# Expert weight loading moved from the planning block to the sync queue of the expert block, interleaved with the row loads

A Trainium2 kernel in raw Bass, reviewed for correctness before it was run.

## The reference

~~~python
import numpy as np
import jax
import jax.numpy as jnp
def _softmax(x, axis=-1):
    return jax.nn.softmax(x, axis=axis)
def _gelu(x):
    return jax.nn.gelu(x, approximate=True)
def _silu(x):
    return jax.nn.silu(x)
def _sigmoid(x):
    return jax.nn.sigmoid(x)
def _layernorm(x, axis=-1, eps=1e-05):
    m = jnp.mean(x, axis=axis, keepdims=True)
    v = jnp.var(x, axis=axis, keepdims=True)
    return (x - m) / jnp.sqrt(v + eps)
def _scatter_add(tgt, idx, src, axis=0):
    return tgt.at[idx].add(src)
def _segment_sum(src, seg, n):
    return jax.ops.segment_sum(src, seg, n)
kernel_name = 'mk_seq_postln_d1_jaxref_r4_f63afd'
def setup_inputs(seed: int=0):
    np.random.seed(seed)
    _w = jnp.asarray
    def _L0_attn_setup():
        import jax, jax.numpy as jnp
        import numpy as np
        import math
        D = 512
        H = 16
        KV = 4
        DH = D // H
        REP = H // KV
        LAMBDA_INIT = 0.8 - 0.6 * math.exp(-0.3 * 0)
        ROPE_BASE = 10000.0
        EPS = 1e-05
        def _rope(x, cos, sin):
            x1, x2 = (x[..., ::2], x[..., 1::2])
            c = cos[None, None]
            s = sin[None, None]
            o1 = x1 * c - x2 * s
            o2 = x1 * s + x2 * c
            return jnp.stack([o1, o2], axis=-1).reshape(x.shape)
        def _forward(x, Wq, Wk, Wv, Wo, lambda_q1, lambda_k1, lambda_q2, lambda_k2, gn_w, gn_b):
            B, T, _ = x.shape
            q = (x @ Wq).reshape(B, T, H, 2 * DH).transpose(0, 2, 1, 3)
            k = (x @ Wk).reshape(B, T, KV, 2 * DH).transpose(0, 2, 1, 3)
            v = (x @ Wv).reshape(B, T, KV, 2 * DH).transpose(0, 2, 1, 3)
            q1, q2 = (q[..., :DH], q[..., DH:])
            k1, k2 = (k[..., :DH], k[..., DH:])
            inv = 1.0 / ROPE_BASE ** (jnp.arange(0, DH, 2, dtype=jnp.float32) / DH)
            freqs = jnp.arange(T, dtype=jnp.float32)[:, None] * inv[None, :]
            cos, sin = (jnp.cos(freqs), jnp.sin(freqs))
            q1, q2 = (_rope(q1, cos, sin), _rope(q2, cos, sin))
            k1, k2 = (_rope(k1, cos, sin), _rope(k2, cos, sin))
            k1 = jnp.repeat(k1, REP, axis=1)
            k2 = jnp.repeat(k2, REP, axis=1)
            v = jnp.repeat(v, REP, axis=1)
            mask = jnp.triu(jnp.full((T, T), -jnp.inf, dtype=x.dtype), k=1)[None, None]
            scale = 1.0 / math.sqrt(DH)
            s1 = jnp.einsum('bhtd,bhsd->bhts', q1, k1) * scale + mask
            s2 = jnp.einsum('bhtd,bhsd->bhts', q2, k2) * scale + mask
            a1 = jax.nn.softmax(s1, axis=-1)
            a2 = jax.nn.softmax(s2, axis=-1)
            lam = jnp.exp(jnp.sum(lambda_q1 * lambda_k1)) - jnp.exp(jnp.sum(lambda_q2 * lambda_k2)) + LAMBDA_INIT
            diff = a1 - lam * a2
            out = jnp.einsum('bhts,bhsd->bhtd', diff, v)
            out = out.transpose(0, 2, 1, 3)
            mean = jnp.mean(out, axis=(1, 3), keepdims=True)
            var = jnp.var(out, axis=(1, 3), keepdims=True)
            out = (out - mean) * jax.lax.rsqrt(var + EPS)
            out = out * gn_w.reshape(1, 1, H, 2 * DH) + gn_b.reshape(1, 1, H, 2 * DH)
            out = out.reshape(B, T, 2 * H * DH) * (1.0 - LAMBDA_INIT)
            return out @ Wo
        key = jax.random.key(seed)
        ks = jax.random.split(key, 12)
        B, T = (1, 512)
        s = 0.02
        return {'x': jax.random.normal(ks[0], (B, T, D), jnp.float32), 'Wq': jax.random.normal(ks[1], (D, 2 * H * DH), jnp.float32) * s, 'Wk': jax.random.normal(ks[2], (D, 2 * KV * DH), jnp.float32) * s, 'Wv': jax.random.normal(ks[3], (D, 2 * KV * DH), jnp.float32) * s, 'Wo': jax.random.normal(ks[4], (2 * H * DH, D), jnp.float32) * s, 'lambda_q1': jax.random.normal(ks[5], (DH,), jnp.float32) * 0.1, 'lambda_k1': jax.random.normal(ks[6], (DH,), jnp.float32) * 0.1, 'lambda_q2': jax.random.normal(ks[7], (DH,), jnp.float32) * 0.1, 'lambda_k2': jax.random.normal(ks[8], (DH,), jnp.float32) * 0.1, 'gn_w': jnp.ones((2 * H * DH,), jnp.float32), 'gn_b': jnp.zeros((2 * H * DH,), jnp.float32)}
    _L0_attn_in = _L0_attn_setup()
    def _L0_ffn_setup():
        import jax, jax.numpy as jnp
        import numpy as np
        B, S, H = (4, 512, 512)
        I = 352
        E = 8
        K = 2
        key = jax.random.key(seed)
        ks = jax.random.split(key, 5)
        sc_h = 1.0 / np.sqrt(H)
        sc_i = 1.0 / np.sqrt(I)
        return {'hidden_states': jax.random.normal(ks[0], (B, S, H), dtype=jnp.float32), 'gate_w': jax.random.normal(ks[1], (E, H), dtype=jnp.float32) * sc_h, 'w_gate': jax.random.normal(ks[2], (E, H, I), dtype=jnp.float32) * sc_h, 'w_up': jax.random.normal(ks[3], (E, H, I), dtype=jnp.float32) * sc_h, 'w_down': jax.random.normal(ks[4], (E, I, H), dtype=jnp.float32) * sc_i}
    _L0_ffn_in = _L0_ffn_setup()
    _d = {'L0_attn_x': _L0_attn_in['x'], 'L0_attn_Wq': _L0_attn_in['Wq'], 'L0_attn_Wk': _L0_attn_in['Wk'], 'L0_attn_Wv': _L0_attn_in['Wv'], 'L0_attn_Wo': _L0_attn_in['Wo'], 'L0_attn_lambda_q1': _L0_attn_in['lambda_q1'], 'L0_attn_lambda_k1': _L0_attn_in['lambda_k1'], 'L0_attn_lambda_q2': _L0_attn_in['lambda_q2'], 'L0_attn_lambda_k2': _L0_attn_in['lambda_k2'], 'L0_attn_gn_w': _L0_attn_in['gn_w'], 'L0_attn_gn_b': _L0_attn_in['gn_b'], 'L0_ffn_gate_w': _L0_ffn_in['gate_w'], 'L0_ffn_w_gate': _L0_ffn_in['w_gate'], 'L0_ffn_w_up': _L0_ffn_in['w_up'], 'L0_ffn_w_down': _L0_ffn_in['w_down']}
    _x0 = _d['L0_attn_x']
    _d['L0_attn_x'] = jax.random.normal(jax.random.fold_in(jax.random.key(seed), 1), (8, 512, 512), dtype=_x0.dtype)
    del _x0
    return _d
def reference(L0_attn_x, L0_attn_Wq, L0_attn_Wk, L0_attn_Wv, L0_attn_Wo, L0_attn_lambda_q1, L0_attn_lambda_k1, L0_attn_lambda_q2, L0_attn_lambda_k2, L0_attn_gn_w, L0_attn_gn_b, L0_ffn_gate_w, L0_ffn_w_gate, L0_ffn_w_up, L0_ffn_w_down):
    def _L0_attn_ref(x, Wq, Wk, Wv, Wo, lambda_q1, lambda_k1, lambda_q2, lambda_k2, gn_w, gn_b):
        import jax, jax.numpy as jnp
        import numpy as np
        import math
        D = 512
        H = 16
        KV = 4
        DH = D // H
        REP = H // KV
        LAMBDA_INIT = 0.8 - 0.6 * math.exp(-0.3 * 0)
        ROPE_BASE = 10000.0
        EPS = 1e-05
        def _rope(x, cos, sin):
            x1, x2 = (x[..., ::2], x[..., 1::2])
            c = cos[None, None]
            s = sin[None, None]
            o1 = x1 * c - x2 * s
            o2 = x1 * s + x2 * c
            return jnp.stack([o1, o2], axis=-1).reshape(x.shape)
        def _forward(x, Wq, Wk, Wv, Wo, lambda_q1, lambda_k1, lambda_q2, lambda_k2, gn_w, gn_b):
            B, T, _ = x.shape
            q = (x @ Wq).reshape(B, T, H, 2 * DH).transpose(0, 2, 1, 3)
            k = (x @ Wk).reshape(B, T, KV, 2 * DH).transpose(0, 2, 1, 3)
            v = (x @ Wv).reshape(B, T, KV, 2 * DH).transpose(0, 2, 1, 3)
            q1, q2 = (q[..., :DH], q[..., DH:])
            k1, k2 = (k[..., :DH], k[..., DH:])
            inv = 1.0 / ROPE_BASE ** (jnp.arange(0, DH, 2, dtype=jnp.float32) / DH)
            freqs = jnp.arange(T, dtype=jnp.float32)[:, None] * inv[None, :]
            cos, sin = (jnp.cos(freqs), jnp.sin(freqs))
            q1, q2 = (_rope(q1, cos, sin), _rope(q2, cos, sin))
            k1, k2 = (_rope(k1, cos, sin), _rope(k2, cos, sin))
            k1 = jnp.repeat(k1, REP, axis=1)
            k2 = jnp.repeat(k2, REP, axis=1)
            v = jnp.repeat(v, REP, axis=1)
            mask = jnp.triu(jnp.full((T, T), -jnp.inf, dtype=x.dtype), k=1)[None, None]
            scale = 1.0 / math.sqrt(DH)
            s1 = jnp.einsum('bhtd,bhsd->bhts', q1, k1) * scale + mask
            s2 = jnp.einsum('bhtd,bhsd->bhts', q2, k2) * scale + mask
            a1 = jax.nn.softmax(s1, axis=-1)
            a2 = jax.nn.softmax(s2, axis=-1)
            lam = jnp.exp(jnp.sum(lambda_q1 * lambda_k1)) - jnp.exp(jnp.sum(lambda_q2 * lambda_k2)) + LAMBDA_INIT
            diff = a1 - lam * a2
            out = jnp.einsum('bhts,bhsd->bhtd', diff, v)
            out = out.transpose(0, 2, 1, 3)
            mean = jnp.mean(out, axis=(1, 3), keepdims=True)
            var = jnp.var(out, axis=(1, 3), keepdims=True)
            out = (out - mean) * jax.lax.rsqrt(var + EPS)
            out = out * gn_w.reshape(1, 1, H, 2 * DH) + gn_b.reshape(1, 1, H, 2 * DH)
            out = out.reshape(B, T, 2 * H * DH) * (1.0 - LAMBDA_INIT)
            return out @ Wo
        return _forward(x, Wq, Wk, Wv, Wo, lambda_q1, lambda_k1, lambda_q2, lambda_k2, gn_w, gn_b)
    def _L0_ffn_ref(hidden_states, gate_w, w_gate, w_up, w_down):
        import jax, jax.numpy as jnp
        import numpy as np
        B, S, H = (4, 512, 512)
        I = 352
        E = 8
        K = 2
        b, s, h = hidden_states.shape
        x = hidden_states.reshape(-1, h)
        router_logits = x @ gate_w.T
        routing_weights = jax.nn.softmax(router_logits, axis=-1)
        topk_w, topk_i = jax.lax.top_k(routing_weights, K)
        topk_w = topk_w / jnp.sum(topk_w, axis=-1, keepdims=True)
        out = jnp.zeros_like(x)
        for e in range(w_gate.shape[0]):
            w_e = jnp.sum(jnp.where(topk_i == e, topk_w, 0.0), axis=-1)
            gated = jax.nn.silu(x @ w_gate[e]) * (x @ w_up[e])
            out = out + w_e[:, None] * (gated @ w_down[e])
        return out.reshape(b, s, h)
    x = L0_attn_x
    x = _layernorm(x + _L0_attn_ref(x, L0_attn_Wq, L0_attn_Wk, L0_attn_Wv, L0_attn_Wo, L0_attn_lambda_q1, L0_attn_lambda_k1, L0_attn_lambda_q2, L0_attn_lambda_k2, L0_attn_gn_w, L0_attn_gn_b), axis=-1)
    x = _layernorm(x + _L0_ffn_ref(x, L0_ffn_gate_w, L0_ffn_w_gate, L0_ffn_w_up, L0_ffn_w_down), axis=-1)
    return x
_drawn_inputs = setup_inputs
def setup_inputs(seed=0):
    import zlib
    import numpy as np
    out = dict(_drawn_inputs(seed))
    spreads = {'L0_attn_gn_w': (1.0, 0.2), 'L0_attn_gn_b': (0.0, 0.1)}
    factors = {'L0_attn_lambda_k1': 3.094, 'L0_attn_lambda_q2': 3.78, 'L0_attn_lambda_k2': 8.0}
    for name, (base, spread) in spreads.items():
        noise = np.random.default_rng([zlib.crc32(name.encode()), seed]).standard_normal(out[name].shape)
        drawn = base * np.exp(spread * noise) if base else spread * noise
        out[name] = jnp.asarray(drawn.astype(out[name].dtype))
    for name, factor in factors.items():
        out[name] = (out[name] * factor).astype(out[name].dtype)
    return out
~~~

## The kernel before

This version passed the check below.

Parts that the change does not touch are left out, as marked.

~~~python
from contextlib import ExitStack
import math
import numpy as np
import concourse.bass as bass
from concourse import mybir
F32 = mybir.dt.float32
F32R = mybir.dt.float32r
BF16 = mybir.dt.bfloat16
I32 = mybir.dt.int32
U32 = mybir.dt.uint32
ALU = mybir.AluOpType
ACT = mybir.ActivationFunctionType
AX = mybir.AxisListType.X
P = 128
B, T, D = 8, 512, 512
H, KV, DH = 16, 4, 32
HD = 2 * DH
RK = H // KV
NT = T // P
DC = D // P
FC = H * HD // P
CQ = RK * HD + 2 * HD
NG = 2 * RK + 2
E, TOPK, I = 8, 2, 352
N = B * T
R = N + P
MT = (TOPK * N + E * (P - 1)) // P + 1
MT += MT % 2
IC = [(o, min(P, I - o)) for o in range(0, I, P)]
EPS = 1e-5
LAMBDA_INIT = 0.8 - 0.6 * math.exp(-0.3 * 0)
NEG = -3.0e38
UNITS = [(0, (0, 1)), (0, (2, 3)), (1, (0, 1)), (1, (2, 3))] + [(i, (h,)) for i in (2, 3) for h in range(RK)]
NU = len(UNITS)
UB = NU * KV
assert UB % 6 == 0
LAG_T, LAG_V = 3, 4
PREP = {0: [("proj", 0)], 2: [("proj", 1)], 3: [("stack", 0)], 4: [("proj", 2)], 5: [("stack", 1)], 6: [("proj", 3)],
        7: [("stack", 2), ("stack", 3)], 8: [("stack", 4), ("stack", 5)], 9: [("stack", 6), ("stack", 7)],
        10: [("stack", 8)], 11: [("stack", 9)]}
PREP_ORDER = [x for s in sorted(PREP) for x in PREP[s]]
PREP_N = len(PREP_ORDER)
PREP_LEAD = 2 * NT + NG
TAIL_PE = {c + 3: [("ctxT", c)] for c in range(FC)}
# ... lines 45 to 52 left out
TAIL_PE[OP0 + 23] = [("xT", 3)]
TAIL_PE[OP0 + 24] = [("logits", 0)]
TAIL_PE[OP0 + 26] = [("rank", 0)]
TAIL_ORDER = [("ctxT", c) for c in range(FC)] + [("gn", 0)] + [("oproj", i) for i in range(NT)] \
    + [("xT", i) for i in range(NT)] + [("logits", 0), ("rank", 0)]
TAIL_N = len(TAIL_ORDER)
def layer_kernel(nc, x, xT_d, wqkv_d, wo_d, lam_d, gnw_d, gnb_d, gate_d, wg_d, wu_d, wd_d,
                 rope_cos_d, rope_sin_d, ident_d, identb_d, maskb_d, tri_d, avg_d, small_d, plan_d, out):
    x1_dram = nc.dram_tensor("x1_rows", [N, D], F32, kind="Internal").ap()
    xs_dram = nc.dram_tensor("expert_in_rows", [E * R, D], F32, kind="Internal").ap()
    ys_dram = nc.dram_tensor("expert_out_rows", [MT * P, D], F32, kind="Internal").ap()
    wsplit_dram = nc.dram_tensor("wqkv_split", [P, KV, DC, 2, CQ], F32, kind="Internal").ap()
    with ExitStack() as keep:
        def sbk(name, shape, dt=F32):
            return keep.enter_context(nc.sbuf_tensor(name, shape, dt))
        ident = sbk("ident", [P, P])
        ones = sbk("ones", [P, P])
        slots = sbk("slots", [P, N // P, TOPK], U32)
        wts = sbk("wts", [P, N // P, TOPK])
        msum = sbk("msum", [P, E])
        exp_tab = sbk("exp_tab", [1, MT], I32)
        row_tab = sbk("row_tab", [1, MT], I32)
        out_slots = sbk("out_slots", [P, N // P, TOPK], U32)
        attention_block(nc, x, xT_d, wqkv_d, wo_d, lam_d, gnw_d, gnb_d, gate_d, rope_cos_d, rope_sin_d,
                        ident_d, identb_d, maskb_d, tri_d, avg_d, small_d, x1_dram, xs_dram, wsplit_dram,
                        ident, ones, slots, wts, msum)
        with ExitStack() as weights:
            wgu = weights.enter_context(nc.sbuf_tensor("wgu", [P, E * DC * 2 * I], F32))
            wd = weights.enter_context(nc.sbuf_tensor("wd", [P, E * len(IC) * D], F32))
            ew_in = [weights.enter_context(nc.semaphore(f"expert_w_in{e}")) for e in range(E)]
            plan_block(nc, plan_d, wg_d, wu_d, wd_d, wgu, wd, ew_in, xs_dram, ones, msum, slots, out_slots,
                       exp_tab, row_tab)
            expert_block(nc, wgu, wd, ew_in, xs_dram, ys_dram, ident, exp_tab, row_tab)
        combine_block(nc, x1_dram, ys_dram, out_slots, wts, out)
def attention_block(nc, x, xT_d, wqkv_d, wo_d, lam_d, gnw_d, gnb_d, gate_d, rope_cos_d, rope_sin_d,
                    ident_d, identb_d, maskb_d, tri_d, avg_d, small_d, x1_dram, xs_dram, wsplit_dram,
                    ident, ones, slots, wts, msum):
    with ExitStack() as ctx:
        def sb(name, shape, dt=F32):
            return ctx.enter_context(nc.sbuf_tensor(name, shape, dt))
        def pb(name, shape, dt=F32):
            return ctx.enter_context(nc.psum_tensor(name, shape, dt))
        def sem(name):
            return ctx.enter_context(nc.semaphore(name))
        wqkv = [sb(f"wqkv{r}", [P, DC, 2, CQ], F32R) for r in range(2)]
        wo = sb("wo", [P, FC, D])
        gate = sb("gate", [P, DC, E])
        rcos = sb("rcos", [P, NT, 2, DH // 2])
        rsin = sb("rsin", [P, NT, 2, DH // 2])
        identb = sb("identb", [P, P], BF16)
        maskb = sb("maskb", [P, P], BF16)
        tri = sb("tri", [P, P])
        avg = sb("avg", [P, P])
        gnw = sb("gnw", [P, FC])
        gnb = sb("gnb", [P, FC])
        small = sb("small", [P, 2, NT, E])
        lam_in = sb("lam_in", [P, 4, DH])
        lam_pr = sb("lam_pr", [P, 2, DH])
        lam_s = sb("lam_s", [P, 2])
        lam_e = sb("lam_e", [P, 2])
        neg_lam = sb("neg_lam", [P, 1])
        eps_t = sb("eps_t", [P, 1])
        xh = sb("xh", [P, DC, T], F32R)
        xl = sb("xl", [P, DC, T], F32R)
        qkv = sb("qkv", [P, NT, CQ])
        ra = sb("ra", [P, NT, NG, DH // 2])
# ... lines 119 to 161 left out
        S = [pb(f"S{r}", [P, 1024]) for r in range(2)]
        PTp = pb("PTp", [P, 512])
        O = pb("O", [P, RK, HD])
# ... lines 165 to 213 left out
        NCONST = 13
        block = ctx.enter_context(nc.Block())
        waited = sem("waited")
        def apart(e):
            e.sem_inc(waited, 1)
        def at_least(e, s, v):
            if not isinstance(v, int) or v > 0:
                e.wait_ge(s, v)
        wraw = [w[:].rearrange("p a b -> p (a b)")[:, k * DC * CQ:(k + 1) * DC * CQ].rearrange("p (c f) -> p c f", c=DC)
                for w in (ctxn, ctxT) for k in range(2)]
        wparts = [w[:] for w in wqkv] + [
            w[:].rearrange("p a b -> p (a b)")[:, 0:DC * 2 * CQ].rearrange("p (c s f) -> p c s f", c=DC, s=2) for w in qT]
        def prep_count(b, kv, kind, j, last=False):
            n = PREP_ORDER.index((kind, j))
            less = sum(k == "proj" for k, _ in PREP_ORDER[:n]) if last and kv == KV - 2 else 0
            return PREP_LEAD + PREP_N * (b * KV + kv) + n + 1 - less
        def tail_count(b, *task):
            return b * TAIL_N + TAIL_ORDER.index(task) + 1
        ACT_TAIL = [("ctxT", c) for c in range(FC)] + [("xT", i) for i in range(NT)]
        DVE_TAIL = [("gn", 0)] + [("oproj", i) for i in range(NT)] + [("logits", 0), ("rank", 0)]
        def tail_bank_free(e, b, *task):
# ... lines 235 to 238 left out
            if before in ACT_TAIL:
                e.wait_ge(tail_act, b * len(ACT_TAIL) + ACT_TAIL.index(before) + 1)
            else:
                e.wait_ge(tail_dve, b * len(DVE_TAIL) + DVE_TAIL.index(before) + 1)
        def batches(eng, body, end):
            body(0, True, False)
            with eng.Fori(1, B - 1) as b:
                body(b, False, False)
            body(B - 1, False, True)
            end(B)
        def steps(b, first, last):
# ... lines 250 to 255 left out
        def preps(s, kv, last):
            for kind, j in PREP.get(s % NU, []):
                if last and (kv == KV - 1 or (kv == KV - 2 and kind == "proj")):
                    continue
                yield kind, j
        @block.sync
        def _(sp):
            sp.dma_start(x1[:], xT_d[:, 0]).then_inc(xT_in, 16)
            for kv in range(KV):
                sp.dma_start(wraw[kv], wqkv_d[:, :, kv, :]).then_inc(wraw_in, 16)
            for dst, src in ((ident[:], ident_d), (rcos[:], rope_cos_d),
                             (rsin[:], rope_sin_d), (lam_in[:], lam_d.unsqueeze(0).broadcast_to([P, 4, DH])),
                             (identb[:], identb_d), (maskb[:], maskb_d), (avg[:], avg_d), (tri[:], tri_d),
                             (gnw[:], gnw_d), (gnb[:], gnb_d), (small[:], small_d), (gate[:], gate_d),
                             (wo[:], wo_d)):
                sp.dma_start(dst, src).then_inc(consts_in, 16)
            sp.wait_ge(wl_ready, KV)
            for kv in range(KV):
                sp.dma_start(wsplit_dram[:, kv], wparts[kv].bitcast(F32)).then_inc(wsplit_stored, 16)
            def load_x(b):
                sp.dma_start(x1[:], x[b].rearrange("(i p) d -> p i d", p=P)).then_inc(x_in, 16)
            def store_x1(b):
                sp.wait_ge(x1_ready, NT * (b + 1))
                sp.dma_start(x1_dram[bass.ds(b * T, T), :].rearrange("(i p) d -> p i d", p=P), x1[:]) \
                  .then_inc(x1_stored, 16)
                sp.wait_ge(x1_stored, 16 * (b + 1))
                apart(sp)
                sp.wait_ge(scattered, 16 * NT * TOPK * (b + 1))
                apart(sp)
            def body(b, first, last):
                if not last:
                    sp.wait_ge(prep_full, prep_count(b, 1, "proj", NT - 1))
                    sp.dma_start(x1[:], xT_d[:, b + 1]).then_inc(xT_in, 16)
                    sp.wait_ge(xl_ready, b + 2)
                if not first:
                    load_x(b - 1)
# ... lines 292 to 298 left out
        def _(pool):
            ROPE_OPS = 12
# ... lines 301 to 362 left out
            def send(b):
                pool.wait_ge(slots_ready, b + 1)
                apart(pool)
                nc.gpsimd.tensor_copy(idx[:], slots[:, bass.ds(b * NT, NT), :]).then_inc(idx_copied, 1)
                pool.wait_ge(idx_copied, b + 1)
                pool.wait_ge(x1_ready, NT * (b + 1))
# ... lines 369 to 383 left out
        def _(pe):
# ... lines 385 to 448 left out
            def tail_task(b, task):
# ... lines 450 to 458 left out
                elif kind == "gn":
                    pe.wait_ge(st_ready, b + 1)
                    tail_bank_free(pe, b, *task)
                    nc.tensor.matmul(tail[:, 0:2 * FC], avg[:], st2[:].rearrange("p c s -> p (c s)"),
                                     start=True, stop=True).then_inc(tail_full, 1)
                elif kind == "oproj":
                    i, q = task[1], task[2]
# ... lines 466 to 641 left out
        def _(dve):
# ... lines 643 to 656 left out
            def maxes(s, u):
                i, heads = UNITS[s % NU]
                dve.wait_ge(scores_ready, u + 1)
                slot, w, k = (256 if i < 2 else 512), P * (i + 1), 2 * len(heads)
                v = S[s % 2][:, 0:k * slot].rearrange("p (k w) -> p k w", w=slot)[:, :, 0:w]
                nc.vector.tensor_reduce(neg_max[s % 3][:, 0:k], v, AX, ALU.max, negate=True).then_inc(max_ready, 1)
            def inverse_sums(sl, u):
                i, heads = UNITS[sl % NU]
                kv = sl // NU
                h0, nh = heads[0], len(heads)
                dve.wait_ge(exp_done, u + 1)
                L, Q = sums[kv % 2], rsum[kv % 2]
                nc.vector.reciprocal(Q[:, i, :, h0:h0 + nh], L[:, i, :, h0:h0 + nh]).then_inc(rsum_step, 1)
            def ratios(sl, u):
                i, heads = UNITS[sl % NU]
                kv = sl // NU
                h0, nh = heads[0], len(heads)
                L, Q, rr = sums[kv % 2], rsum[kv % 2], rho[kv % 2]
                dve.wait_ge(rsum_step, u + 1)
# ... lines 676 to 678 left out
            def mix(sl, u):
                i, heads = UNITS[sl % NU]
                rr = rho[sl // NU % 2]
                slot, w = (256 if i < 2 else 512), P * (i + 1)
                dve.wait_ge(rho_step, u + 1)
                at_least(dve, pT_full, u - 2)
                for a, h in enumerate(heads):
                    e1 = expd[sl % 3][:, 2 * a * slot:2 * a * slot + w]
                    e2 = expd[sl % 3][:, (2 * a + 1) * slot:(2 * a + 1) * slot + w]
# ... lines 688 to 702 left out
            LINKS = 21
# ... lines 704 to 707 left out
            def tail_work(b, what, j):
                if what == "bn":
                    dve.wait_ge(tail_act, b * len(ACT_TAIL) + j + 1)
                    ins = nc.vector.bn_stats(out=bn[:, j, :], in_=ctxT[:, j, :])
                    if j == FC - 1:
# ... lines 713 to 721 left out
                elif what == "gvar":
                    dve.wait_ge(tail_full, tail_count(b, "gn", 0))
                    ins = nc.vector.tensor_copy(gst[:].rearrange("p c s -> p (c s)"), tail[:, 0:2 * FC])
                    ins.then_inc(tail_dve, 1)
                    dve.wait_ge(tail_dve, b * len(DVE_TAIL) + 1)
                    link(b, nc.vector.tensor_tensor(gvar[:], gst[:, :, 0], gst[:, :, 0], ALU.mult))
                    nc.vector.tensor_tensor(gvar[:], gst[:, :, 1], gvar[:], ALU.subtract).then_inc(gvar_ready, 1)
# ... lines 729 to 741 left out
                elif what == "resid":
# ... lines 743 to 745 left out
                    nc.vector.tensor_tensor(x1[:, j, :], tail[:], x1[:, j, :], ALU.add).then_inc(tail_dve, 1)
                    dve.wait_ge(tail_dve, b * len(DVE_TAIL) + DVE_TAIL.index(("oproj", j)) + 1)
                    link(b, nc.vector.bn_stats(out=bx[:, j, :], in_=x1[:, j, :]))
                    apart(dve)
# ... lines 750 to 758 left out
                elif what == "route":
                    dve.wait_ge(tail_full, tail_count(b, "logits", 0))
                    nc.vector.tensor_copy(lg[:].rearrange("p i e -> p (i e)"), tail[:, 0:NT * E]).then_inc(tail_dve, 1)
                    dve.wait_ge(tail_dve, b * len(DVE_TAIL) + DVE_TAIL.index(("logits", 0)) + 1)
                    apart(dve)
                    for i in range(NT):
# ... lines 765 to 776 left out
                    nc.vector.tensor_tensor(member[:], pick[:, 0], pick[:, 1], ALU.add).then_inc(member_ready, 1)
                elif what == "slots":
                    dve.wait_ge(tail_full, tail_count(b, "rank", 0))
                    nc.vector.tensor_tensor(rank[:].rearrange("p i e -> p (i e)"), tail[:, 0:NT * E],
                                            small[:, 1].rearrange("p i e -> p (i e)"), ALU.add).then_inc(tail_dve, 1)
                    dve.wait_ge(tail_dve, b * len(DVE_TAIL) + DVE_TAIL.index(("rank", 0)) + 1)
                    for k in range(TOPK):
                        nc.vector.tensor_tensor(pr[:, k], rank[:], pick[:, k], ALU.mult)
                    link(b, nc.vector.tensor_reduce(msum_t[:], member[:].rearrange("p i e -> p e i"), AX, ALU.add))
                    nc.vector.tensor_tensor(msum[:], msum[:], msum_t[:], ALU.add)
                    here = bass.ds(b * NT, NT)
                    link(b, nc.vector.tensor_reduce(slotf[:].rearrange("p k i -> p (k i)"),
                                                    pr[:].rearrange("p k i e -> p (k i) e"), AX, ALU.add))
                    nc.vector.tensor_copy(slots[:, here, :], slotf[:].rearrange("p k i -> p i k")).then_inc(slots_ready, 1)
                    dve.wait_ge(ed_ready, b + 1)
                    link(b, nc.vector.tensor_scalar(ed1[:], ed[:], 1.0, None, ALU.add))
# ... lines 793 to 804 left out
            mine[OP0 + 25] = [("route", 0)]
            mine[OP0 + 27] = [("slots", 0)]
            def body(b, first, last):
                links[0] = 0
                for s, kv, u in steps(b, first, last):
                    if lagged(b, s, LAG_V + 1, first):
                        scale_out(b if s > LAG_V else b - 1, *lagged(b, s, LAG_V + 1, first))
                    maxes(s, u)
                    if lagged(b, s, 1, first):
# ... lines 814 to 838 left out
                assert links[0] == LINKS, links[0]
            def low_x(b):
                dve.wait_ge(xh_ready, b + 1)
                nc.vector.tensor_tensor(xl[:], x1[:], xh[:].bitcast(F32), ALU.subtract).then_inc(xl_ready, 1)
            nc.vector.memset(ones[:], 1.0)
            nc.vector.memset(msum[:], 0.0)
            nc.vector.memset(eps_t[:], EPS).then_inc(lam_step, 1)
            low_x(0)
            dve.wait_ge(wraw_in, 16 * KV)
            for kv in range(KV):
                hi, lo = wparts[kv][:, :, 0, :], wparts[kv][:, :, 1, :]
                nc.vector.tensor_copy(hi, wraw[kv]).then_inc(wh_ready, 1)
                dve.wait_ge(wh_ready, kv + 1)
                nc.vector.tensor_tensor(lo, wraw[kv], hi.bitcast(F32), ALU.subtract).then_inc(wl_ready, 1)
            dve.wait_ge(consts_in, 16 * NCONST)
            lv = lam_in[:].rearrange("p (c two) d -> p c two d", two=2)
            nc.vector.tensor_tensor(lam_pr[:], lv[:, :, 0], lv[:, :, 1], ALU.mult).then_inc(lam_step, 1)
            dve.wait_ge(lam_step, 2)
            nc.vector.tensor_reduce(lam_s[:], lam_pr[:], AX, ALU.add).then_inc(lam_step, 1)
            dve.wait_ge(lam_exp, 1)
            nc.vector.scalar_tensor_tensor(out=neg_lam[:], in0=lam_e[:, 1:2], scalar=-LAMBDA_INIT, in1=lam_e[:, 0:1],
                                           op0=ALU.add, op1=ALU.subtract).then_inc(lam_ready, 1)
            dve.wait_ge(lam_ready, 1)
            high_parts(0)
            if HI_LAG == 0:
                high_parts(1)
            batches(nc.vector, body, end)
HI_STEP = 0
X_STEP = 8
HI_LAG = 1
def plan_block(nc, plan_d, wg_d, wu_d, wd_d, wgu, wd, ew_in, xs_dram, ones, msum, slots, out_slots, exp_tab, row_tab):
    with ExitStack() as ctx:
        def sb(name, shape, dt=F32):
            return ctx.enter_context(nc.sbuf_tensor(name, shape, dt))
        def sem(name):
            return ctx.enter_context(nc.semaphore(name))
        plan = sb("plan", [P, 2 * E + E * E + 2 * MT * E])
        zrow = sb("zrow", [P, D])
        cnt = sb("cnt", [P, E])
        padf = sb("padf", [P, E])
        padi = sb("padi", [P, E], U32)
        ni = sb("ni", [P, E], I32)
        ni2 = sb("ni2", [P, E], I32)
        nt = sb("nt", [P, E])
        gap = sb("gap", [P, E])
        sf = sb("sf", [P, N // P * TOPK])
        so = sb("so", [P, N // P * TOPK])
        hop = sb("hop", [P, E - 1, N // P * TOPK])
        cp = sb("cp", [1, E, E])
        ci = sb("ci", [1, E])
        ge = sb("ge", [1, MT, E])
        gn = sb("gn", [1, MT, E])
        ek = sb("ek", [1, MT])
        sk = sb("sk", [1, MT])
        live = sb("live", [1, MT])
        jk = sb("jk", [1, MT])
        rk = sb("rk", [1, MT])
        cps = ctx.enter_context(nc.psum_tensor("cps", [P, E], F32))
        plan_in = sem("plan_in")
        cnt_full = sem("cnt_full")
        chain = sem("chain")
        pad_ready = sem("pad_ready")
        padded = sem("padded")
        block = ctx.enter_context(nc.Block())
        wgu_v = wgu[:].rearrange("p (e c g i) -> p e c g i", e=E, c=DC, g=2)
        wd_v = wd[:].rearrange("p (e c d) -> p e c d", e=E, c=len(IC))
        def load_weights(eng, half):
            for e in range(E):
                if e == 1:
                    eng.wait_ge(padded, 16 * E)
                if half == 0:
                    for g, w in enumerate((wg_d, wu_d)):
                        eng.dma_start(wgu_v[:, e, :, g, :], w[e].rearrange("(c p) i -> p c i", p=P)).then_inc(ew_in[e], 16)
                else:
                    eng.dma_start(wd_v[:, e, 0:2, :], wd_d[e, 0:2 * P].rearrange("(c p) d -> p c d", p=P)) \
                       .then_inc(ew_in[e], 16)
                    eng.dma_start(wd_v[0:I - 2 * P, e, 2, :], wd_d[e, 2 * P:I]).then_inc(ew_in[e], 16)
        region = plan[:, 0:E]
        incl = plan[0:1, 2 * E:2 * E + E * E].rearrange("p (a b) -> p a b", a=E)
        kio = plan[0:1, 2 * E + E * E:2 * E + E * E + MT * E].rearrange("p (k e) -> p k e", e=E)
        @block.sync
        def _(sp):
            sp.dma_start(plan[:], plan_d).then_inc(plan_in, 16)
            load_weights(sp, 0)
        @block.scalar
        def _(act):
            load_weights(act, 1)
        @block.tensor
        def _(pe):
            nc.tensor.matmul(cps[:], ones[:], msum[:], start=True, stop=True).then_inc(cnt_full, 1)
        @block.gpsimd
        def _(pool):
            pool.wait_ge(pad_ready, 1)
            for e in range(E):
                nc.gpsimd.indirect_dma_start(xs_dram, bass.IndirectOffsetOnAxis(ap=padi[:, e:e + 1], axis=0),
                                             zrow[:], None).then_inc(padded, 16)
            pool.wait_ge(padded, 16 * E)
        @block.vector
        def _(dve):
            links = [0]
            def link(ins):
                links[0] += 1
                ins.then_inc(chain, 1)
                dve.wait_ge(chain, links[0])
            nc.vector.memset(zrow[:], 0.0)
            dve.wait_ge(plan_in, 16)
            dve.wait_ge(cnt_full, 1)
            link(nc.vector.tensor_copy(cnt[:], cps[:]))
            link(nc.vector.tensor_tensor(padf[:], cnt[:], region, ALU.add))
            nc.vector.tensor_copy(padi[:], padf[:]).then_inc(pad_ready, 1)
            link(nc.vector.tensor_scalar(nt[:], cnt[:], float(P - 1), None, ALU.add))
            link(nc.vector.tensor_copy(ni[:], nt[:]))
            link(nc.vector.tensor_scalar(ni2[:], ni[:], P.bit_length() - 1, None, ALU.arith_shift_right))
            link(nc.vector.tensor_copy(nt[:], ni2[:]))
            nc.vector.tensor_copy(sf[:], slots[:].rearrange("p t k -> p (t k)"))
            link(nc.vector.tensor_scalar(gap[:], nt[:], float(P), -float(R), ALU.mult, ALU.add))
            for e in range(1, E):
                ins = nc.vector.tensor_scalar(hop[:, e - 1, :], sf[:], float(e * R), gap[:, e - 1:e], ALU.is_ge, ALU.mult)
            link(ins)
            link(nc.vector.tensor_reduce(so[:], hop[:].rearrange("p e s -> p s e"), AX, ALU.add))
            link(nc.vector.tensor_tensor(so[:], so[:], sf[:], ALU.add))
            nc.vector.tensor_copy(out_slots[:].rearrange("p t k -> p (t k)"), so[:])
            link(nc.vector.tensor_tensor(cp[:], incl, nt[0:1, :].unsqueeze(1).broadcast_to([1, E, E]), ALU.mult))
            link(nc.vector.tensor_reduce(ci[:], cp[:], AX, ALU.add))
            link(nc.vector.tensor_tensor(ge[:], kio, ci[:].unsqueeze(1).broadcast_to([1, MT, E]), ALU.is_ge))
            link(nc.vector.tensor_tensor(gn[:], ge[:], nt[0:1, :].unsqueeze(1).broadcast_to([1, MT, E]), ALU.mult))
            nc.vector.tensor_reduce(ek[:], ge[:], AX, ALU.add)
            link(nc.vector.tensor_reduce(sk[:], gn[:], AX, ALU.add))
            link(nc.vector.tensor_scalar(live[:], ge[:, :, E - 1], -1.0, 1.0, ALU.mult, ALU.add))
            link(nc.vector.tensor_tensor(jk[:], kio[:, :, 0], sk[:], ALU.subtract))
            link(nc.vector.tensor_tensor(jk[:], jk[:], live[:], ALU.mult))
            link(nc.vector.tensor_tensor(ek[:], ek[:], live[:], ALU.mult))
            link(nc.vector.tensor_scalar(rk[:], ek[:], float(R), None, ALU.mult))
            link(nc.vector.scalar_tensor_tensor(out=rk[:], in0=jk[:], scalar=float(P), in1=rk[:],
                                                op0=ALU.mult, op1=ALU.add))
            nc.vector.tensor_copy(exp_tab[:], ek[:])
            link(nc.vector.tensor_copy(row_tab[:], rk[:]))
def expert_block(nc, wgu, wd, ew_in, xs_dram, ys_dram, ident, exp_tab, row_tab):
    with ExitStack() as ctx:
        def sb(name, shape, dt=F32):
            return ctx.enter_context(nc.sbuf_tensor(name, shape, dt))
        def pb(name, shape):
            return ctx.enter_context(nc.psum_tensor(name, shape, F32))
        def sem(name):
            return ctx.enter_context(nc.semaphore(name))
        GU = 2 * I
        xin = [sb(f"xin{r}", [P, D]) for r in range(2)]
        xinT = [sb(f"xinT{r}", [P, D]) for r in range(2)]
        sg = [sb(f"sg{r}", [P, I]) for r in range(2)]
        hid = [sb(f"hid{r}", [P, I]) for r in range(2)]
        hidT = [sb(f"hidT{r}", [P, 3 * P]) for r in range(2)]
        yo = [sb(f"yo{r}", [P, D]) for r in range(2)]
        xTp = pb("xTp", [P, 512])
        G = [pb(f"G{r}", [P, 512]) for r in range(2)]
        U = [pb(f"U{r}", [P, 512]) for r in range(2)]
        hTp = pb("hTp", [P, 512])
        Y = [pb(f"Y{r}", [P, 512]) for r in range(2)]
        w_ready = sem("w_ready")
        rows_in = [sem(f"rows_in{r}") for r in range(2)]
        xT_full = sem("e_xT_full")
        xT_out = sem("e_xT_out")
        g_full = sem("g_full")
        gu_full = sem("gu_full")
        silu_done = sem("silu_done")
        hid_ready = sem("hid_ready")
        hT_full = sem("hT_full")
        hT_out = sem("hT_out")
        y_full = sem("y_full")
        y_out = sem("y_out")
        y_stored = [sem(f"y_stored{r}") for r in range(2)]
        block = ctx.enter_context(nc.Block())
        @block.sync
        def _(sp):
            def load(k, r, wait):
                row = nc.sync.value_load(row_tab[0:1, bass.ds(k, 1)], min_val=0, max_val=(E - 1) * R + N)
                if wait:
                    sp.wait_ge(xT_full, k - 1)
                sp.dma_start(xin[r][:], xs_dram[bass.ds(row, P), :]).then_inc(rows_in[r], 16)
            load(0, 0, False)
            load(1, 1, False)
            with nc.sync.Fori(1, MT // 2) as m:
                for r in range(2):
                    load(m * 2 + r, r, True)
        @block.scalar
        def _(act):
            def take_xT(k, r):
                act.wait_ge(xT_full, k + 1)
                if not (isinstance(k, int) and k < 2):
                    act.wait_ge(gu_full, k - 1)
                nc.scalar.activation(xinT[r][:], xTp[:], ACT.Copy).then_inc(xT_out, 1)
            def silu(k, r):
                act.wait_ge(g_full, k + 1)
                if not (isinstance(k, int) and k < 2):
                    act.wait_ge(hid_ready, k - 1)
                nc.scalar.activation(sg[r][:], G[r][:, 0:I], ACT.Silu).then_inc(silu_done, 1)
            def store(k, r):
                act.wait_ge(y_out, k + 1)
                act.dma_start(ys_dram[bass.ds(k * P, P), :], yo[r][:]).then_inc(y_stored[r], 16)
            take_xT(0, 0)
            take_xT(1, 1)
            silu(0, 0)
            def pair(m):
                for r in range(2):
                    k = m * 2 + r
                    take_xT(k + 2, r)
                    silu(k + 1, 1 - r)
                    store(k, r)
            pair(0)
            with nc.scalar.Fori(1, MT // 2 - 1) as m:
                pair(m)
            silu(MT - 1, 1)
            store(MT - 2, 0)
            store(MT - 1, 1)
            for r in range(2):
                act.wait_ge(y_stored[r], 16 * MT // 2)
        @block.gpsimd
        def _(pool):
            for e in range(E):
                pool.wait_ge(ew_in[e], 16 * 4)
                pool.sem_inc(w_ready, 1)
        @block.tensor
        def _(pe):
            def expert(k):
                return nc.tensor.value_load(exp_tab[0:1, bass.ds(k, 1)], min_val=0, max_val=E - 1)
            def x_transpose(k, r):
                pe.wait_ge(rows_in[r], fills(k, r))
                if not (isinstance(k, int) and k == 0):
                    pe.wait_ge(xT_out, k)
                for c in range(DC):
                    mm = nc.tensor.transpose(xTp[:, c * P:(c + 1) * P], xin[r][:, c * P:(c + 1) * P], ident[:])
                mm.then_inc(xT_full, 1)
            def fills(k, r):
                return 16 * (k // 2 + 1) if isinstance(k, int) else (k - r) * 8 + 16
            def gate_up(k, r, half, e):
                if half == 0:
                    pe.wait_ge(w_ready, e + 1)
                    pe.wait_ge(xT_out, k + 1)
                    if not (isinstance(k, int) and k < 2):
                        pe.wait_ge(hid_ready, k - 1)
                ps = (G, U)[half][r]
                for c in range(DC):
                    mm = nc.tensor.matmul(ps[:, 0:I], xinT[r][:, c * P:(c + 1) * P],
                                          wgu[:, bass.ds(e * (DC * GU) + (c * GU + half * I), I)],
                                          start=(c == 0), stop=(c == DC - 1))
                mm.then_inc((g_full, gu_full)[half], 1)
            def h_transpose(k, r):
                pe.wait_ge(hid_ready, k + 1)
                if not (isinstance(k, int) and k == 0):
                    pe.wait_ge(hT_out, k)
                for n, (o, w) in enumerate(IC):
                    mm = nc.tensor.transpose(hTp[0:w, n * P:(n + 1) * P], hid[r][:, o:o + w], ident[:])
                mm.then_inc(hT_full, 1)
            def down(k, r, e):
                pe.wait_ge(hT_out, k + 1)
                if not (isinstance(k, int) and k < 2):
                    pe.wait_ge(y_out, k - 1)
                for n, (o, w) in enumerate(IC):
                    mm = nc.tensor.matmul(Y[r][:], hidT[r][0:w, n * P:(n + 1) * P],
                                          wd[0:w, bass.ds(e * (len(IC) * D) + n * D, D)],
                                          start=(n == 0), stop=(n == len(IC) - 1))
                mm.then_inc(y_full, 1)
            def step(k, r, last=False):
# ... lines 1101 to 1117 left out
            pair(0)
            with nc.tensor.Fori(1, MT // 2 - 1) as m:
                pair(m)
            step(MT - 2, 0)
            step(MT - 1, 1, last=True)
        @block.vector
        def _(dve):
            def hidden(k, r):
# ... lines 1126 to 1137 left out
            def take_y(k, r):
                dve.wait_ge(y_full, k + 1)
                if not (isinstance(k, int) and k < 2):
                    dve.wait_ge(y_stored[r], 16 * (k // 2) if isinstance(k, int) else (k - r) * 8)
                nc.vector.tensor_copy(yo[r][:], Y[r][:]).then_inc(y_out, 1)
            hidden(0, 0)
# ... lines 1144 to 1150 left out
            pair(0)
            with nc.vector.Fori(1, MT // 2 - 1) as m:
                pair(m)
            hidden(MT - 1, 1)
# ... lines 1155 to 1157 left out
def combine_block(nc, x1_dram, ys_dram, slots, wts, out):
    NTT = N // P
    with ExitStack() as ctx:
        def sb(name, shape, dt=F32):
            return ctx.enter_context(nc.sbuf_tensor(name, shape, dt))
        def sem(name):
            return ctx.enter_context(nc.semaphore(name))
        G = 4
# ... lines 1166 to 1185 left out
        def apart(e):
            e.sem_inc(waited, 1)
        block = ctx.enter_context(nc.Block())
        rounds = NTT // G
        out_f = out.rearrange("b t d -> (b t) d")
        @block.sync
        def _(sp):
            with nc.sync.Fori(0, rounds) as m:
                for r in range(G):
                    t = m * G + r
                    sp.wait_ge(idx_ready, t + 1)
                    sp.dma_start(xr[r][:], x1_dram[bass.ds(t * P, P), :]).then_inc(x_in[r], 16)
        @block.gpsimd
        def _(pool):
            def gather(t, r, wait):
                if wait:
                    pool.wait_ge(summed, t - G + 1)
                    apart(pool)
                nc.gpsimd.tensor_copy(idx[r][:], slots[:, bass.ds(t, 1), :].rearrange("p a k -> p (a k)")) \
                  .then_inc(idx_ready, 1)
                pool.wait_ge(idx_ready, t + 1)
                apart(pool)
                for k in range(TOPK):
                    nc.gpsimd.indirect_dma_start(ya[r][:, k, :], None, ys_dram,
                                                 bass.IndirectOffsetOnAxis(ap=idx[r][:, k:k + 1], axis=0)) \
                      .then_inc(gathered[r], 16)
            for r in range(G):
                gather(r, r, False)
            with nc.gpsimd.Fori(1, rounds) as m:
                for r in range(G):
                    gather(m * G + r, r, True)
        @block.scalar
        def _(act):
            def root(t, r):
# ... lines 1220 to 1224 left out
            act.wait_ge(eps_set, 1)
            with nc.scalar.Fori(0, rounds) as m:
                for r in range(G):
                    root(m * G + r, r)
# ... lines 1229 to 1232 left out
        def _(dve):
            CH = 4
# ... lines 1235 to 1265 left out
def kernel(L0_attn_x, L0_attn_Wq, L0_attn_Wk, L0_attn_Wv, L0_attn_Wo, L0_attn_lambda_q1, L0_attn_lambda_k1,
# ... lines 1267 to 1310 left out
    args = [nc.dram_tensor(f"in_{n}", arrays[n].shape, mybir.dt.from_np(arrays[n].dtype), kind="ExternalInput").ap()
            for n in names]
    o = nc.dram_tensor("out_y", (B, T, D), F32, kind="ExternalOutput").ap()
# ... lines 1314 to 1317 left out
~~~

## The change

Only expert 0's weights are now fetched while the routing plan is computed. The other seven experts' weights are fetched inside the expert block, on the sync queue, spaced between the token-tile loads of the first fourteen tiles. The early tiles' rows then no longer queue behind a long run of weight transfers, and each expert's weights should still arrive before its tiles are reached. One shared `load_weights(sp, e)` closure replaces the two half loaders that ran on sync and scalar.

~~~diff
--- before.py
+++ after.py
@@ -79,11 +79,18 @@
         with ExitStack() as weights:
             wgu = weights.enter_context(nc.sbuf_tensor("wgu", [P, E * DC * 2 * I], F32))
             wd = weights.enter_context(nc.sbuf_tensor("wd", [P, E * len(IC) * D], F32))
             ew_in = [weights.enter_context(nc.semaphore(f"expert_w_in{e}")) for e in range(E)]
-            plan_block(nc, plan_d, wg_d, wu_d, wd_d, wgu, wd, ew_in, xs_dram, ones, msum, slots, out_slots,
+            wgu_v = wgu[:].rearrange("p (e c g i) -> p e c g i", e=E, c=DC, g=2)
+            wd_v = wd[:].rearrange("p (e c d) -> p e c d", e=E, c=len(IC))
+            def load_weights(sp, e):
+                for g, w in enumerate((wg_d, wu_d)):
+                    sp.dma_start(wgu_v[:, e, :, g, :], w[e].rearrange("(c p) i -> p c i", p=P)).then_inc(ew_in[e], 16)
+                sp.dma_start(wd_v[:, e, 0:2, :], wd_d[e, 0:2 * P].rearrange("(c p) d -> p c d", p=P)).then_inc(ew_in[e], 16)
+                sp.dma_start(wd_v[0:I - 2 * P, e, 2, :], wd_d[e, 2 * P:I]).then_inc(ew_in[e], 16)
+            plan_block(nc, plan_d, load_weights, xs_dram, ones, msum, slots, out_slots,
                        exp_tab, row_tab)
-            expert_block(nc, wgu, wd, ew_in, xs_dram, ys_dram, ident, exp_tab, row_tab)
+            expert_block(nc, wgu, wd, ew_in, load_weights, xs_dram, ys_dram, ident, exp_tab, row_tab)
         combine_block(nc, x1_dram, ys_dram, out_slots, wts, out)
 def attention_block(nc, x, xT_d, wqkv_d, wo_d, lam_d, gnw_d, gnb_d, gate_d, rope_cos_d, rope_sin_d,
                     ident_d, identb_d, maskb_d, tri_d, avg_d, small_d, x1_dram, xs_dram, wsplit_dram,
                     ident, ones, slots, wts, msum):
@@ -865,9 +872,9 @@
             batches(nc.vector, body, end)
 HI_STEP = 0
 X_STEP = 8
 HI_LAG = 1
-def plan_block(nc, plan_d, wg_d, wu_d, wd_d, wgu, wd, ew_in, xs_dram, ones, msum, slots, out_slots, exp_tab, row_tab):
+def plan_block(nc, plan_d, load_weights, xs_dram, ones, msum, slots, out_slots, exp_tab, row_tab):
     with ExitStack() as ctx:
         def sb(name, shape, dt=F32):
             return ctx.enter_context(nc.sbuf_tensor(name, shape, dt))
         def sem(name):
@@ -899,31 +906,15 @@
         chain = sem("chain")
         pad_ready = sem("pad_ready")
         padded = sem("padded")
         block = ctx.enter_context(nc.Block())
-        wgu_v = wgu[:].rearrange("p (e c g i) -> p e c g i", e=E, c=DC, g=2)
-        wd_v = wd[:].rearrange("p (e c d) -> p e c d", e=E, c=len(IC))
-        def load_weights(eng, half):
-            for e in range(E):
-                if e == 1:
-                    eng.wait_ge(padded, 16 * E)
-                if half == 0:
-                    for g, w in enumerate((wg_d, wu_d)):
-                        eng.dma_start(wgu_v[:, e, :, g, :], w[e].rearrange("(c p) i -> p c i", p=P)).then_inc(ew_in[e], 16)
-                else:
-                    eng.dma_start(wd_v[:, e, 0:2, :], wd_d[e, 0:2 * P].rearrange("(c p) d -> p c d", p=P)) \
-                       .then_inc(ew_in[e], 16)
-                    eng.dma_start(wd_v[0:I - 2 * P, e, 2, :], wd_d[e, 2 * P:I]).then_inc(ew_in[e], 16)
         region = plan[:, 0:E]
         incl = plan[0:1, 2 * E:2 * E + E * E].rearrange("p (a b) -> p a b", a=E)
         kio = plan[0:1, 2 * E + E * E:2 * E + E * E + MT * E].rearrange("p (k e) -> p k e", e=E)
         @block.sync
         def _(sp):
             sp.dma_start(plan[:], plan_d).then_inc(plan_in, 16)
             load_weights(sp, 0)
-        @block.scalar
-        def _(act):
-            load_weights(act, 1)
         @block.tensor
         def _(pe):
             nc.tensor.matmul(cps[:], ones[:], msum[:], start=True, stop=True).then_inc(cnt_full, 1)
         @block.gpsimd
@@ -972,9 +963,9 @@
             link(nc.vector.scalar_tensor_tensor(out=rk[:], in0=jk[:], scalar=float(P), in1=rk[:],
                                                 op0=ALU.mult, op1=ALU.add))
             nc.vector.tensor_copy(exp_tab[:], ek[:])
             link(nc.vector.tensor_copy(row_tab[:], rk[:]))
-def expert_block(nc, wgu, wd, ew_in, xs_dram, ys_dram, ident, exp_tab, row_tab):
+def expert_block(nc, wgu, wd, ew_in, load_weights, xs_dram, ys_dram, ident, exp_tab, row_tab):
     with ExitStack() as ctx:
         def sb(name, shape, dt=F32):
             return ctx.enter_context(nc.sbuf_tensor(name, shape, dt))
         def pb(name, shape):
@@ -1015,9 +1006,14 @@
                     sp.wait_ge(xT_full, k - 1)
                 sp.dma_start(xin[r][:], xs_dram[bass.ds(row, P), :]).then_inc(rows_in[r], 16)
             load(0, 0, False)
             load(1, 1, False)
-            with nc.sync.Fori(1, MT // 2) as m:
+            load_weights(sp, 1)
+            for m in range(1, E - 1):
+                for r in range(2):
+                    load(m * 2 + r, r, True)
+                load_weights(sp, m + 1)
+            with nc.sync.Fori(E - 1, MT // 2) as m:
                 for r in range(2):
                     load(m * 2 + r, r, True)
         @block.scalar
         def _(act):
~~~

## The check

The check is the build for the chip, then a run in the instruction-level simulator with its race detector on. The run must end, and the outputs must be finite and agree with the reference within bounds. The ways it can end:

A. it passes
B. a data race: two accesses to the same memory (SBUF, PSUM or DRAM) that nothing orders, a PSUM bank conflict among them
C. a semaphore race: a wait that different increments can meet, or an increment or clear that is not ordered with a wait and can change what the wait sees
D. deadlock or hang: instructions wait on each other for ever, whether the build finds the cycle, the simulator stops, or the run times out
E. NaN or inf turns up in an output or on the way
F. wrong values: finite, but they differ from the reference by more than the check allows
G. a read of memory that was never written or still holds another tile's data, or an access out of bounds
H. the build refuses the kernel: no space, an operand or instruction that the hardware rules do not allow, or a check of the builder such as low-precision accumulation
I. the chip stops the program with an error

## The review, before the run

**Coverage and counts.** MT = (8192 + 1016)//128 + 1 = 72, so `MT // 2` is 36.
- `load_weights(sp, 0)` runs in the plan block and `load_weights(sp, 1)` after the first two row loads. `load_weights(sp, m + 1)` for m = 1..6 covers experts 2..7. Each expert is loaded exactly once.
- Each call issues four DMAs, two for `wgu` and two for `wd`, each adding 16 to `ew_in[e]`. That meets `pool.wait_ge(ew_in[e], 16 * 4)`, and 64 can only be reached when all four have landed.
- Row loads cover k = 0, 1, then 2..13 unrolled, then 14..71 from `Fori(E - 1, MT // 2)`. All 72 tiles appear once, with parity r unchanged, so `fills(k, r)` on PE still matches `rows_in[r]`.

**Deadlock (least trusted place).** A weight load now sits behind PE progress. Expert m+1 is issued after `load(2m+1)`, which waits for `xT_full` >= 2m. PE meanwhile stops in `pe.wait_ge(w_ready, e + 1)`.
- Expert 1 has no such wait.
- Expert 2 needs two transposes, expert 3 needs four, and expert 7 needs twelve.
- A cycle would need experts 0..m together to own fewer than about 2m tiles. That means roughly two per expert or less, with some variation from the PE lookahead in the lines left out.
- The inputs route 8192 rows over 8 experts with random gate weights on normalised rows, about 1024 rows or 8 tiles each. Expert 2 starts near tile 16 and expert 7 near tile 56, far beyond the thresholds.
- Tiles past the end have `ek` multiplied by `live`, so they name expert 0, which is already resident.
- A pathological routing could hang this version where the old one could not. These inputs are not close to that.

**Removed wait on `padded`.** SP and ACT no longer wait for the padding writes.
- Pool still ends with `pool.wait_ge(padded, 16 * E)`, and the block end orders this before SP reads `xs_dram`. That block end was already relied on, because SP's `value_load(row_tab...)` reads what DVE writes late in the plan block.
- `zrow` is not reused before its DMAs finish, for the same reason.

**`wgu`/`wd` reuse.** Both tensors and `ew_in` live in the outer `weights` stack, beyond both blocks.
- Expert 0's early load was already unguarded by `padded`. The other loads now start later than before, so reuse of attention memory is no riskier.
- The block-local tensors of the plan and expert blocks are separate allocations from the weights.
- PE reads an expert's slice only after `w_ready`, which Pool alone increments, in expert order. In-flight loads write other experts' slices.
- `wd` chunk 2 is written on 96 partitions and read as `wd[0:w, ...]` with w = 96, so no unwritten bytes are read.

**`xin` reuse.** `sp.wait_ge(xT_full, k - 1)` means the transpose of tile k−2 has read the buffer. For k = 2..13 the values are 1..12, as in the old loop. That transpose also waited for the earlier DMA on the same semaphore, so two fills of one `rows_in[r]` are never in flight together.

**Builder.**
- The plan block has no scalar body now. The combine block appears to lack a tensor body in the same way, so a missing engine looks allowed.
- `bass.ds(k, 1)` with an integer k was already used for k = 0 and 1.
- SP now emits 16 `value_load`s instead of 4, so sequencer registers are the one build question. PE already combines several such loads with many derived offsets, and the attention loops use many register expressions, so temporaries appear to be recycled.
- SBUF and semaphore allocations are unchanged.

**Numerics.** Shapes, access patterns and arithmetic are identical. Only the issue order and the queue for `wd` change.

Chances: A 89%, B 2%, C 1%, D 4%, E 0.5%, F 0.5%, G 0.5%, H 2%, I 0.5%.
Forecast: A.

## The result

The version passed the check.

## Why

**Order of waits between SP and PE.** This is the riskiest place. In SP's program, `load_weights(sp, m + 1)` stands after `load(2m+1, ...)`, which waits `sp.wait_ge(xT_full, k - 1)`. Expert e >= 2 is therefore issued only once `xT_full` has reached 2(e−1).

In PE's program, `gate_up` for tile k waits `pe.wait_ge(w_ready, e + 1)`, then `pe.wait_ge(xT_out, k + 1)`. That tile's transpose has to come earlier in PE's own order, since nothing else could let `xT_out` reach k+1. A PE held at tile k has therefore already given at least k+1 increments of `xT_full`.

SP gets through if k+1 >= 2(e−1), so it is enough for this wait that the first tile of expert e is number 2e−3 or later. For expert 7 that is tile 11. The 8192 routed rows average 1024 per expert, or 8 tiles, so expert 7 starts near tile 56. The actual row counts are not shown, but the run ended.

A slip in the spacing would break this. With one expert per eight pairs of tiles, expert 3 would need 32 transposes, while PE would stop near tile 24 waiting for it. Each engine would then wait for the other (not run).

**Semaphore totals.** Each `load_weights(sp, e)` issues four DMAs of 16 on `ew_in[e]`, and Pool waits `pool.wait_ge(ew_in[e], 16 * 4)`. The total of 64 is reached only when all four have landed. One `load_weights(sp, 0)`, one `load_weights(sp, 1)` and the calls for m = 1..6 reach each of the eight experts once. With one expert left out, Pool would never pass its wait (not run).

**Row loads.** MT is 72. Tiles 0 and 1 come first, the unrolled loop gives 2..13, and `Fori(E - 1, MT // 2)` gives 14..71. Leaving the loop start at 1 would load tiles 2..13 twice and shift every later fill of `rows_in[r]` against `fills(k, r)` (not run).

`sp.wait_ge(xT_full, k - 1)` still means that tile k−2 has been transposed out of `xin[r]` before it is refilled. That transpose first waited for its own DMA, so two fills never share `rows_in[r]` in flight.

**The dropped wait on `padded`.** Rows are read from `xs_dram` in the next block, and Pool ends its plan body with `pool.wait_ge(padded, 16 * E)`. The block end must order this. The earlier version, which passed, already needed that ordering: SP's `value_load` of `row_tab` reads what DVE writes at the end of the plan block.

**Weights in flight across the blocks.** `wgu`, `wd` and `ew_in` belong to the outer `weights` stack, so no block-local buffer can take their space. `w_ready` rises in expert order, and a later load writes another expert's slice. Dead tiles name expert 0, because `ek` is multiplied by `live`.

**Not settled.** Nothing shown says whether the change saves time. The pass also does not show how uneven a routing this order of loads tolerates. The bound above comes from the code, and only one outcome is shown.

## On a chip

No chip run is shown, so the real speed of the weight transfers beside the row loads on one SP queue is open. By the Trainium skill's page "DMA: Bandwidth & Descriptors", only the full semaphore increment tells that data has landed, and the waits for 64 on `ew_in[e]` and for `fills(k, r)` on `rows_in[r]` keep to that. The bound on uneven routing rests on the code and holds at any speed.

## The review in hindsight

The forecast was right. The deciding step was to put a number on the new dependence: "Expert m+1 is issued after `load(2m+1)`, which waits for `xT_full` >= 2m", set against first tiles near 16 and 56. It also counted the loads and tiles completely, and it found the ordering for the dropped `padded` wait in a block end that the earlier version already needed.

One place stayed looser than the code allows. The cycle was bounded at "roughly two per expert or less, with some variation from the PE lookahead in the lines left out". The printed `pe.wait_ge(xT_out, k + 1)` in `gate_up` already guarantees k+1 transposes before PE can stop for good on missing weights. The safe condition is thus first tile >= 2e−3, and any lookahead only adds to it.

The remarks on the missing scalar body and on the 16 `value_load`s rested on likeness to other blocks. They were worded as appearances. The build accepted both the missing body and the 16 loads, which does not show whether registers are recycled.

## What to carry to other kernels

When loads move onto a queue that also waits for its consumer's progress, write down what progress each load needs and how much the consumer is sure to have made when it stops for that load. The first must never exceed the second, and where it depends on the data, as with routed tile counts, state the bound. When a loop is partly unrolled, count the union of trips and the total on every semaphore. When a wait is removed, find the later wait, or the wait on another engine followed by a block end, that still orders the same accesses; for a DMA, look for an engine that still waits for its full semaphore count.
